# A change to a kernel

A Trainium2 kernel in raw Bass. Each change is traced through the code before it is run; then its result is given, and at the end why.

## The inputs

The reference program's inputs, by name, type and shape:

~~~text
x: float32 [32, 128, 128]
ctx_1024: float32 [32, 128, 128]
L0_xattn_Wg: float32 [128, 8]
L0_xattn_bg: float32 [8]
L0_xattn_W1: float32 [8, 128, 512]
L0_xattn_b1: float32 [8, 512]
L0_xattn_W2: float32 [8, 512, 128]
L0_xattn_b2: float32 [8, 128]
L0_ffn_Wg: float32 [16, 128]
L0_ffn_W1: float32 [16, 128, 128]
L0_ffn_b1: float32 [16, 128]
L0_ffn_W2: float32 [16, 128, 128]
L0_ffn_b2: float32 [16, 128]
L0_ffn_W3: float32 [16, 128, 128]
L0_ffn_b3: float32 [16, 128]
L1_xattn_Wq: float32 [128, 128]
L1_xattn_Wk: float32 [128, 128]
L1_xattn_Wv: float32 [128, 128]
L1_xattn_bv: float32 [128]
L1_xattn_Wo: float32 [128, 128]
L1_xattn_bo: float32 [128]
L1_ffn_ln_gamma: float32 [128]
L1_ffn_ln_beta: float32 [128]
L1_ffn_fc1_q: int32 [128, 512]
L1_ffn_fc1_scales: float32 [1, 512]
L1_ffn_fc1_bias: float32 [512]
L1_ffn_fc2_q: int32 [512, 128]
L1_ffn_fc2_scales: float32 [4, 128]
L1_ffn_fc2_bias: float32 [128]
~~~

## The kernel

This version passes the check below. Parts that the changes do not touch are left out, as marked.

~~~python
import numpy as np
import concourse.bass as bass
from concourse import mybir
from contextlib import ExitStack
F32 = mybir.dt.float32
F32R = mybir.dt.float32r
BF16 = mybir.dt.bfloat16
F16 = mybir.dt.float16
I32 = mybir.dt.int32
U32 = mybir.dt.uint32
ALU = mybir.AluOpType
ACT = mybir.ActivationFunctionType
AX = mybir.AxisListType.X
P = 128
NB = 8
BT = 512
NT = BT // P
# ... lines 18 to 20 left out
BH = NB // NH2
# ... lines 22 to 33 left out
RB = P + EB
NH, HD = 16, 8
HG = 4
SG = NH // HG
MASKED = -1e30
STEPS = NB * SG
# ... lines 40 to 42 left out
def build(nc, x, ctxT, first, early, c_kv, c_ones, a_w1, a_w2, b_w1, b_w3, b_w2, late, b_b2, c_w, d_fc1, d_fc2, d_scales, out):
    with ExitStack() as ctx:
        def sb(name, shape, dt=F32):
            return ctx.enter_context(nc.sbuf_tensor(name, shape, dt))
        def sem(name):
            return ctx.enter_context(nc.semaphore(name))
# ... lines 49 to 51 left out
        tr_ps = ctx.enter_context(nc.psum_tensor("tr_ps", [P, BT], F32))
        xt_a = nc.dram_tensor("a_tokens", (TH * P, P), F32, kind="Internal").ap()
        xs_a = nc.dram_tensor("a_slots", (GA * BT, P), F32, kind="Internal").ap()
        ys_a = [nc.dram_tensor(f"a_rows{h}", (GA * BT, P), F32, kind="Internal").ap() for h in range(NH2)]
        xt_b = [nc.dram_tensor(f"b_tokens{h}", (TH * P, RB), F32, kind="Internal").ap() for h in range(NH2)]
        ys_b = [nc.dram_tensor(f"b_rows{h}", (GB * BT, P), F32, kind="Internal").ap() for h in range(NH2)]
        brow = nc.dram_tensor("bias_rows", (3, EA * FA + EA * P), BF16, kind="Internal").ap()
        brow2 = nc.dram_tensor("bias_rows2", (3, 2 * EB * P), BF16, kind="Internal").ap()
        k_half = nc.dram_tensor("k_halves", (2, NB * P, BT), F32, kind="Internal").ap()
        k_img = nc.dram_tensor("k_strips", (STEPS * P, BT), F32, kind="Internal").ap()
        v_img = nc.dram_tensor("v_rows", (NB * P, VW), F32, kind="Internal").ap()
        nought = nc.dram_tensor("nought", (P, NT * BT), F32, kind="Internal").ap()
        X = sb("X", [P, NB * BT])
# ... lines 65 to 122 left out
        KDS, KPS, QPS = 3, 3, 4
        kdiag = [part(region1, k, NT * BT, NT, BT) for k in range(KDS)]
        qdiag = [part(region1, KDS + k, NT * BT, NT, BT) for k in range(2)]
# ... lines 126 to 135 left out
        qs = hl
# ... lines 137 to 143 left out
        nmpad = cpad[:, BT:2 * BT].rearrange("p (b h r) -> p b h r", b=NT, h=HG)
# ... lines 145 to 150 left out
        negmax = sb("negmax", [P, 2, NT, HG])
        nm16 = sb("nm16", [P, 2, NT, HG], BF16)
        rden = sb("rden", [P, NT, HG])
        b2b = sb("b2b", [EB, P])
        combT = xnt[0:EB, :]
        BIASW = (AW + 2 * BW + EA * P) // P
        biasr, io128 = zb[:, 0, 0:BIASW], zb[:, 0, BIASW:BIASW + P]
        biasq = zb[:, 0, BIASW + P:3 * BIASW + P].rearrange("p (k w) -> p k w", k=2)
        bias16 = zb[:, 1, 0:2 * BIASW].bitcast(BF16)[:, 0:3 * BIASW].rearrange("p (k w) -> p k w", k=3)
        gates = sb("gates", [P, NH2, 2, TH])
        gap = sb("gap", [P, NH2, TH])
        idx_a = sb("idx_a", [P, NH2, 2, TH], I32)
        idx_b = sb("idx_b", [P, NH2, 2, TH], I32)
        eid_a = sb("eid_a", [P, NH2, GA * NT], I32)
        eid_b = sb("eid_b", [P, NH2, GA * NT], I32)
        idx_sa = sb("idx_sa", [P, GA * NT], I32)
        idx_sb = sb("idx_sb", [P, NH2, GB * NT], I32)
        gsel = sb("gsel", [P, NH2, GB * NT, NG])
        w4 = sb("w4", [P, 3, NT, EG])
        wbs = spread(wide[:, 0, 0, P:P + EB], [RB, TH], [1, EB])
        small = sb("small", [P, 4, GA * NT])
        wtmp = small[:, 2:4].rearrange("p k n -> p (k n)")[:, 0:NT * EG * NG]
        mx8 = raw[:, 1, 0:8 * TH].rearrange("p (t k) -> p t k", t=TH)
        in_first, in_late = sem("in_first"), sem("in_late")
        in_ctx, in_x = [sem(f"in_ctx{k}") for k in range(BH + 1)], [sem(f"in_x{k}") for k in range(BH + 1)]
        in_raw = [sem(f"in_raw{k}") for k in range(4)]
        in_aside = sem("in_aside")
        consts, const_step = sem("consts"), sem("const_step")
        raw_hi, raw_lo = sem("raw_hi"), [sem(f"raw_lo{k}") for k in range(2)]
        bias_split, bias_out, bias_in = sem("bias_split"), sem("bias_out"), sem("bias_in")
        biased = sem("biased")
        logits_a, exp_in, exp_done = sem("logits_a"), sem("exp_in"), sem("exp_done")
        chosen, counted, idx_ready, eid_ready = sem("chosen"), sem("counted"), sem("idx_ready"), sem("eid_ready")
        dve = sem("dve")
        cleared = sem("cleared")
        filled_a = sem("filled_a")
        tab_a, tab_b = sem("tab_a"), [sem(f"tab_b{h}") for h in range(NH2)]
        hots, inv_mm, slots_ready = sem("hots"), sem("inv_mm"), sem("slots_ready")
        w_sel, row_a = sem("w_sel"), sem("row_a")
        var_s, rstd_s, xn_a, nb_ready = sem("var_s"), sem("rstd_s"), sem("xn_a"), sem("nb_ready")
        scat = sem("scat")
        x_ld, x_got = ([sem(f"{n}{k}") for k in range(3)] for n in ("x_ld", "x_got"))
        y_st = [sem(f"y_st{k}") for k in range(2)]
        y_ld = [sem(f"y_ld{k}") for k in range(2)]
        s_xT, s_xh, s_xl = sem("s_xT"), sem("s_xh"), sem("s_xl")
        a_up, a_relu, a_hT, a_hh, a_hl, a_down, a_y = (sem(n) for n in (
            "a_up", "a_relu", "a_hT", "a_hh", "a_hl", "a_down", "a_y"))
        a_yc, b_yc = sem("a_yc"), sem("b_yc")
        a_sum = sem("a_sum")
        b_z1, b_up, b_sg, b_sw, b_hb, b_hT, b_hh, b_hl, b_down, b_y = (sem(n) for n in (
            "b_z1", "b_up", "b_sg", "b_sw", "b_hb", "b_hT", "b_hh", "b_hl", "b_down", "b_y"))
        r_xn, r_fwd, r_xTf, r_logits, r_scores, r_sgm = (sem(n) for n in (
            "r_xn", "r_fwd", "r_xTf", "r_logits", "r_scores", "r_sgm"))
        wts_ready, b2_T, b2_comb, b2_done, b2_sum = (sem(n) for n in ("wts_ready", "b2_T", "b2_comb", "b2_done", "b2_sum"))
        b_sum = sem("b_sum")
# ... lines 206 to 212 stand in the diff
        xT_done, xTh_ready, xTl_ready = sem("xT_done"), sem("xTh_ready"), sem("xTl_ready")
# ... lines 214 to 220 stand in the diff
        dequant, beta_done = sem("dequant"), sem("beta_done")
        d_up, d_hf, d_hh, d_hl, d_down = (sem(n) for n in ("d_up", "d_hf", "d_hh", "d_hl", "d_down"))
        NA, NBT = NH2 * SA, NH2 * SB
        first_a = [h * SA + g * NT for h in range(NH2) for g in range(GA)]
        first_b = [h * SB + g * NT for h in range(NH2) for g in range(GB)]
        QA, QB = len(first_a), len(first_b)
        def group_a(n):
            h, T = divmod(n, SA)
            return h * GA + T // NT, T % NT
        def group_b(m):
            h, T = divmod(m, SB)
            return h * GB + T // NT, T % NT
        def pair_of(group, n):
            g, j = group(n)
            return 2 * g + j // 2, j % 2
        def ends_pair(n, S):
            T = n % S
            return T % 2 == 1 or T == S - 1
        CMB = ((7, 11, 16, 21), (7, 11, 15, 19))
        STT = ((8, 12, 17, 22), (8, 12, 16, 20))
        APP = ((10, 14, 19, 23), (9, 13, 17, 21))
        FWD = ((12, 16, 21, 25), (11, 15, 19, 23))
        LOG = ((13, 17, 22, 26), (12, 16, 20, 24))
        SGM, GRP, MSK, PRE, TOP, POS, WTS, HOT, EID, INV, SLT = (
            (26, 24), (27, 25), (28, 25), (28, 26), (31, 26), (29, 28), (33, 29), (34, 30), (37, 33), (36, 32), (38, 33))
        CH, PAIRS = 4, 8
        ESC = 2
        KVB = (6, 7, 0, 1, 2, 3, 4, 5)
        KAT, VAT = [3 * i + 4 for i in range(NB)], [3 * i + 5 for i in range(NB)]
        B2A, B2B = (0, 2, 4, 6), (1, 3, 5, 7)
        CMB2 = (4, 7, 10, 13)
        def blk(i, p, shift):
            return (i * 2 + (p + shift + NB)) % NB
        def at(stage, i, p, per_block, count):
            return i * (2 * per_block) + ((stage * NB + p) * per_block + count)
        C0 = STAGE_C * NB
        def mm3(dst, wh, wl, xh, xl, start=True, stop=True):
            nc.tensor.matmul(dst, wh, xh, start=start, stop=False)
            nc.tensor.matmul(dst, wh, xl, start=False, stop=False)
            return nc.tensor.matmul(dst, wl, xh, start=False, stop=stop)
        class Chain:
            def __init__(self, eng):
                self.eng, self.base, self.n, self.per = eng, 0, 0, 10 ** 6
            def begin(self, i, p, per_block, start):
                self.per, self.n = per_block, 0
                self.base = i * (2 * per_block) + (start + p * per_block)
            def __call__(self, ins):
                ins.then_inc(dve, 1)
                self.n += 1
                self.eng.wait_ge(dve, self.base + self.n)
            def end(self):
                assert self.n == self.per, (self.n, self.per)
        raw_src = []
        for e in range(EA):
# ... lines 275 to 279 left out
        for src, wh, wl in ((b_w1, bw1h, bw1l), (b_w3, bw3h, bw3l)):
            for q in range(EB // EQ):
                raw_src.append((src[:, q * BT:(q + 1) * BT], wh[:, q * BT:(q + 1) * BT], wl[:, q * BT:(q + 1) * BT]))
# ... lines 283 to 314 left out
        HT = BH * BT
        block = ctx.enter_context(nc.Block())
        @block.sync
        def _(sp):
# ... lines 319 to 322 left out
            def load_raw(k):
# ... lines 324 to 326 left out
                dst = raw_ring[raw_slot(k)][:, 0:raw_src[k][0].shape[1]]
                sp.dma_start(dst if k < NRAW_C else dst.bitcast(I32), raw_src[k][0]).then_inc(in_raw[raw_slot(k)], 16)
            def fill_a(g0, g1):
                src = spread(sg[:, 1, :], [0, (g1 - g0) * NT], [1, P])
                rows = xs_a[g0 * BT:g1 * BT, :]
                sp.dma_start(rows.rearrange("(p j) d -> p j d", p=P), src).then_inc(filled_a, 16)
# ... lines 333 to 358 left out
            sp.dma_start(k_img.rearrange("(n r) c -> n r c", r=4 * HD)[:, 3 * HD:, :],
                         bass.AP(c_ones.tensor, c_ones.offset, [[0, STEPS * HG], [BT, HD], [1, BT]])).then_inc(k_done, 16)
# ... lines 361 to 373 left out
            def store_kv(i):
                b = KVB[i]
                rows = slice(b * P, (b + 1) * P)
                sp.wait_ge(kv_lo, 2 * i + 2)
                sp.dma_start(k_half[0, rows, :], k_hi[i % 2].bitcast(F32)).then_inc(k_st[i % 2], 16)
                sp.dma_start(k_half[1, rows, :], k_lo[i % 2].bitcast(F32)).then_inc(k_st[i % 2], 16)
                sp.dma_start(v_img[rows, :], v_out).then_inc(v_st, 16)
            def lay_k(i):
                b = KVB[i]
                sp.wait_ge(k_st[i % 2], 32 * (i // 2 + 1))
                for r in range(3):
                    dst = k_img[b * SG * P:(b + 1) * SG * P, :].rearrange("(n r) c -> n r c", r=4 * HD)
                    src = k_half[r // 2, b * P:(b + 1) * P, :].rearrange("(n r) c -> n r c", r=HD)
                    sp.dma_start(dst[:, r * HD:(r + 1) * HD, :], src).then_inc(k_done, 16)
            def load_kd(s):
# ... lines 389 to 391 left out
                for h in range(HG):
                    sp.dma_start(kdiag[k][32 * h:32 * h + 32, :, h * P:(h + 1) * P].bitcast(F32),
                                 k_img[s * P + 32 * h:s * P + 32 * h + 32, :].rearrange("r (b c) -> r b c", b=NT)).then_inc(kd_ld[k], 16)
            def load_kp(s):
                if s >= KPS:
                    sp.wait_ge(c_s2, NT * (s - KPS + 1))
                sp.dma_start(kp[s % KPS].bitcast(F32), k_img[s * P:(s + 1) * P, :]).then_inc(kp_ld[s % KPS], 16)
            def load_tail():
                sp.wait_ge(b_sum, NB - 1)
                sp.dma_start(scales[:], d_scales.rearrange("p (k n) -> p k n", k=2)).then_inc(in_aside, 16)
                load_raw(NRAW_C)
                load_raw(NRAW_C + 1)
            def load_v(b):
                if b >= 2:
                    sp.wait_ge(c_pv, NT * SG * (b - 1))
                sp.dma_start(vals[:, b % 2, 0:VW], v_img[b * P:(b + 1) * P, :]).then_inc(v_ld[b % 2], 16)
            def store_rows(q):
                if q < QA:
                    sp.wait_ge(a_y, 2 * q + 2)
                    h, g = divmod(q, GA)
                    dst = ys_a[h][g * BT:(g + 1) * BT, :]
                else:
                    sp.wait_ge(b_y, 2 * (q - QA) + 2)
                    h, g = divmod(q - QA, GB)
                    dst = ys_b[h][g * BT:(g + 1) * BT, :]
                sp.dma_start(dst.rearrange("(p j) d -> p (j d)", j=NT), yo[:, q % 2, :]).then_inc(y_st[q % 2], 16)
            sp.wait_ge(slots_ready, 1)
            for i in (2, 3):
                load_ctx(i)
            sp.wait_ge(filled_a, 80)
            sp.dma_start(wkv, c_kv).then_inc(in_late, 16)
            nraw = NRAW_A + 2
            for q in range(QA + QB):
                if GA <= q + 2 < QA:
                    load_slots(q + 2)
                store_rows(q)
                for i in range(NB):
                    if 4 * q < VAT[i] + 2 <= 4 * q + 4:
                        store_kv(i)
                        if i + 4 < NB:
                            load_ctx(i + 4)
                        if i:
                            lay_k(i - 1)
                if q == GA - 3:
                    lay_k(NB - 1)
                if q == QA + 1:
                    for k in range(KDS + 2):
                        sp.dma_start(region1[:, k * NT * BT:(k + 1) * NT * BT].bitcast(F32), nought).then_inc(diag_clear, 16)
                if q == QA + GB:
                    sp.wait_ge(diag_clear, 16 * (KDS + 2))
                    sp.wait_ge(k_done, 16 + 48 * NB)
                    for k in range(3):
                        load_kd(k)
                        load_kp(k)
                while nraw < NRAW_B and split_step(nraw - 2) < 4 * q + 4:
                    load_raw(nraw)
                    nraw += 1
                if q == QA + GB + 3:
                    sp.wait_ge(slots_ready, 3)
                    load_raw(NRAW_B)
            sp.wait_ge(w_sel, QB)
            sp.wait_ge(b_up, NBT)
# ... lines 454 to 468 stand in the diff
                    load_kp(tau + 2)
                if tau % SG == 2 and 2 <= tau // SG + 1 < NB:
                    load_v(tau // SG + 1)
                if tau == 18:
                    load_tail()
            for b in range(NB):
                sp.wait_ge(x_updated, STAGE_D * NB + 2 + b)
                sp.dma_start(out[b * BT:(b + 1) * BT, :].rearrange("(t p) d -> p t d", p=P),
                             X[:, b * BT:(b + 1) * BT].rearrange("p (t d) -> p t d", t=NT)).then_inc(stored, 16)
            sp.wait_ge(stored, 16 * NB)
        @block.gpsimd
        def _(pool):
            g = nc.gpsimd
            n = 0
            def step(ins):
                nonlocal n
                ins.then_inc(const_step, 1)
                n += 1
                pool.wait_ge(const_step, n)
            g.memset(mhalf[:], -0.5)
            step(g.memset(ident[:], 0.0))
            step(g.affine_select(out=ident[:], in_=ident[:], compare_op=ALU.not_equal, fill=1.0, base=0,
                                 pattern=[[-1, P]], channel_multiplier=1))
            step(g.memset(lower[:], 1.0))
            step(g.memset(upper[:], 1.0))
            step(g.affine_select(out=lower[:], in_=lower[:], compare_op=ALU.is_gt, fill=0.0, base=0,
                                 pattern=[[1, EA], [-1, EA]], channel_multiplier=0))
            step(g.affine_select(out=upper[:], in_=upper[:], compare_op=ALU.is_ge, fill=0.0, base=0,
                                 pattern=[[-1, EA], [1, EA]], channel_multiplier=0))
            g.memset(ones16[:], 1.0)
            step(g.memset(before16[:], 1.0))
            step(g.affine_select(out=before16[:], in_=before16[:], compare_op=ALU.is_gt, fill=0.0, base=0,
                                 pattern=[[1, P]], channel_multiplier=-1))
            g.memset(veps[:], 1.0).then_inc(consts, 1)
            g.memset(brows[:].bitcast(F32), 0.0).then_inc(cleared, 1)
            step(g.memset(reset[:], 1.0))
            g.memset(reset[:].rearrange("p (t e) -> p t e", e=EB)[:, :, 0:1], 0.0)
            step(g.memset(maskq[:], 0.0))
            step(g.affine_select(out=maskq[:], in_=maskq[:], compare_op=ALU.is_gt, fill=MASKED, base=0,
                                 pattern=[[-1, P]], channel_multiplier=1))
            g.memset(maskq[0:1, 0:1], 0.0).then_inc(consts, 1)
            def power(b, count):
                t0 = (b % BH) * NT
                pool.wait_ge(var_s, count)
                g.tensor_tensor(rstds[:, t0:t0 + NT], vepss[:, t0:t0 + NT], mhalf[:, 0, :], ALU.pow).then_inc(rstd_s, 1)
            def split_low(k):
                _, wh, wl = raw_src[k]
                pool.wait_ge(raw_hi, k + 1)
                g.tensor_tensor(wl, raw_view(k), wh.bitcast(F32), ALU.subtract).then_inc(raw_lo[lo_engine(k)], 1)
            def scatter_a(b, lo=0, hi=2 * NT):
                i = b % BH
                if b == BH and lo == 0:
                    pool.wait_ge(idx_ready, 2)
                    pool.wait_ge(filled_a, 64)
# ... lines 523 to 528 left out
            def gather_slots(q):
# ... lines 530 to 540 left out
                for j in range(tiles_of(q)):
                    if q < GA:
                        src, rows, w = xt_a, idx_sa[:, q * NT + j:q * NT + j + 1], P
                    else:
                        h, gq = divmod(q - QA, GB)
                        src, rows, w = xt_b[h], idx_sb[:, h, gq * NT + j:gq * NT + j + 1], RB
                    g.indirect_dma_start(xr[:, q % 3, j * RB:j * RB + w], None, src,
                                         bass.IndirectOffsetOnAxis(ap=rows.bitcast(U32), axis=0)).then_inc(x_got[q % 3], 16)
            def gather(ys, idx, b):
                h, i = divmod(b, BH)
                for j in range(NT):
                    for k in range(2):
                        t = i * NT + j
                        g.indirect_dma_start(yg[:, b % 2, k, j * P:(j + 1) * P], None, ys[h],
                                             bass.IndirectOffsetOnAxis(ap=idx[:, h, k, t:t + 1].bitcast(U32), axis=0)
                                             ).then_inc(y_ld[b % 2], 16)
# ... lines 557 to 565 left out
            def gather_b(b, lo=0, hi=2 * NT):
# ... lines 567 to 570 left out
                for jk in range(lo, hi):
                    j, k = divmod(jk, 2)
                    t = i * NT + j
                    g.indirect_dma_start(yg[:, b % 2, k, j * P:(j + 1) * P], None, ys_b[h],
                                         bass.IndirectOffsetOnAxis(ap=idx_b[:, h, k, t:t + 1].bitcast(U32), axis=0)
                                         ).then_inc(y_ld[b % 2], 16)
# ... lines 577 to 606 left out
            gather_slots(7)
            scatter_a(6, 0, 4)
            gather_slots(8)
            scatter_a(6, 4, 8)
            gather_slots(9)
            scatter_a(7)
            gather_a(0)
            gather_a(1)
            power(0, NB + 1)
            gather_a(2)
            power(1, NB + 2)
            gather_a(3)
            power(2, NB + 3)
            power(3, NB + 4)
            for q in range(QA, QA + 3):
                gather_slots(q)
            gather_a(4)
            gather_slots(QA + 3)
            gather_a(5)
            power(4, NB + 5)
            gather_slots(QA + 4)
            gather_a(6)
            power(5, NB + 6)
            gather_slots(QA + 5)
            gather_a(7)
            power(6, NB + 7)
            gather_slots(QA + 6)
            power(7, NB + 8)
            for q in range(QA + 7, QA + GB):
                gather_slots(q)
            for q in range(QA + GB, QA + GB + 3):
                gather_slots(q)
            rows_b_landed(0)
            gather_b(0)
            gather_b(1)
            gather_slots(QA + GB + 3)
            gather_b(2)
            gather_slots(QA + GB + 4)
            gather_b(3)
            for q in range(QA + GB + 5, QA + QB):
                gather_slots(q)
            pool.wait_ge(a_down, NA)
            g.memset(flat(place).bitcast(F32), 0.0).then_inc(c_sel, 1)
            pool.wait_ge(c_sel, 1)
            heads = ident[:].rearrange("p (h d) -> p h d", d=HD)
            for which, copies in enumerate(((0, 2), (1,))):
                rows = place[:, which].rearrange("p g (j r) -> p (g j) r", j=HG)
                for r in copies:
                    g.tensor_copy(rows[:, :, r * HD:(r + 1) * HD], heads).then_inc(c_sel, 1)
            pool.wait_ge(var_ready, 1)
            g.tensor_tensor(rstd[:], veps[:], mhalf[:], ALU.pow).then_inc(rstd_ready, 1)
            pool.wait_ge(w_sel, QB)
            g.memset(vals[:, :, VW:], 0.0).then_inc(c_sel, 1)
            def mask_keys(s, b):
# ... lines 661 to 671 stand in the diff
                b = (tau + 7) // SG
                if tau % SG == 1 and 1 <= b <= NB:
                    pool.wait_ge(var_ready, C0 + b + 1)
                    g.tensor_tensor(rstd[:], veps[:], mhalf[:], ALU.pow).then_inc(rstd_ready, 1)
                    pool.wait_ge(rstd_ready, C0 + b + 1)
                if -4 <= tau < 12:
                    if tau == -4:
                        rows_b_landed(1)
                    i = (tau + 4) % SG
                    gather_b(BH + (tau + 4) // SG, 2 * i, 2 * i + 2)
            def rstd_step(stage, i, p):
                pool.wait_ge(var_ready, at(stage, i, p, 1, 2))
                g.tensor_tensor(rstd[:], veps[:], mhalf[:], ALU.pow).then_inc(rstd_ready, 1)
            with pool.Fori(0, NB // 2) as i:
                for p in range(2):
                    rstd_step(STAGE_D, i, p)
        def ln_stats(eng, link, off):
            for t in range(NT):
                ins = nc.vector.bn_stats(st[:, t, :], X[:, bass.ds(off + t * P, P)])
            link(ins)
            nc.vector.memset(carry[:], 0.0)
            for t in range(NT):
                ins = nc.vector.bn_aggr(mv[:, t, :], st[:, t, :])
            link(ins)
            link(nc.vector.tensor_scalar_add(veps[:, 0, :], mv[:, :, 1], EPS))
            nc.vector.scalar_tensor_tensor(veps[:, 1, :], veps[:, 0, :], EPS, mv[:, :, 1],
                                           op0=ALU.mult, op1=ALU.add).then_inc(var_ready, 1)
        def ln_apply(off, twice=0):
            for t in range(NT):
                ins = nc.vector.tensor_scalar(xnt[:, t * P:(t + 1) * P], X[:, bass.ds(off + t * P, P)],
                                              mv[:, t, 0:1], rstd[:, twice, t:t + 1], ALU.subtract, ALU.mult)
            ins.then_inc(xn_ready, 1)
        def write_back(eng, stage, i, p):
            eng.wait_ge(back_done, at(stage, i, p, 1, 1))
            xs = X[:, bass.ds(blk(i, p, -1) * BT, BT)]
            nc.vector.tensor_tensor(xs, xs, tr_ps[:], ALU.add).then_inc(x_updated, 1)
            eng.wait_ge(x_updated, at(stage, i, p, 1, 1))
        def apply_next(eng, stage, i, p, twice=0):
            eng.wait_ge(rstd_ready, at(stage, i, p, 1, 2))
            ln_apply(blk(i, p, 1) * BT, twice)
        def low_next(eng, stage, i, p):
            eng.wait_ge(xTh_ready, at(stage, i, p, 1, 2))
            nc.vector.tensor_tensor(xTl[:, 1 - p, :], tr_ps[:], xTh[:, 1 - p, :].bitcast(F32),
                                    ALU.subtract).then_inc(xTl_ready, 1)
        def high_next(eng, stage, i, p):
            eng.wait_ge(xT_done, at(stage, i, p, 1, 2))
            nc.scalar.activation(xTh[:, 1 - p, :], tr_ps[:], ACT.Copy).then_inc(xTh_ready, 1)
        @block.vector
        def _(eng):
            v = nc.vector
            link = Chain(eng)
            eng.sem_inc(x_updated, 1)
            eng.sem_inc(acc_ready, 1)
            eng.sem_inc(d_hl, 2)
# ... lines 726 to 742 left out
            def rank_of(vals, T, E, r1, r2, dst):
# ... lines 744 to 752 left out
                link(v.tensor_reduce(dst, a1, AX, ALU.add))
# ... lines 754 to 810 left out
            def inverted(part, n, dst):
                eng.wait_ge(inv_mm, CH * (part + 1))
                v.tensor_copy(dst, cb_ps[:, 2 * P:2 * P + n]).then_inc(slots_ready, 1)
# ... lines 814 to 858 left out
            def apply_rows(b, dst, pitch):
                for t in range(NT):
                    tt = (b % BH) * NT + t
                    ins = v.tensor_scalar(dst[:, t * pitch:t * pitch + P], X[:, b * BT + t * P:b * BT + (t + 1) * P],
# ... lines 863 to 869 left out
            def shifts(b, n=1):
                t0 = (b % BH) * NT
                tiles = slice(t0, t0 + n * NT)
# ... lines 873 to 902 left out
            def combine_a(b):
                h, i = divmod(b, BH)
                eng.wait_ge(y_ld[b % 2], 16 * 2 * NT * (b // 2 + 1))
# ... lines 906 to 915 left out
            def combine_b(b):
                eng.wait_ge(y_ld[b % 2], 16 * 2 * NT * (NB // 2 + b // 2 + 1))
# ... lines 918 to 1000 left out
            def rows_out(q, j, pair, copied, count, done):
# ... lines 1002 to 1004 left out
                dst = yo[:, q % 2, (j - odd) * P:(j + 1) * P].rearrange("p (t d) -> p t d", t=odd + 1)
                v.tensor_tensor(dst, dst, yv[:, 0:odd + 1, 0, :], ALU.add).then_inc(done, 1)
# ... lines 1007 to 1043 left out
            for n in range(NA):
# ... lines 1045 to 1052 left out
                if h == 0:
# ... lines 1054 to 1071 left out
                    for i in range(NB):
# ... lines 1073 to 1075 left out
                        if T == VAT[i] + 1:
# ... lines 1077 to 1079 left out
                            dst = v_out.rearrange("p (n d) -> p n d", d=HD + 1)[:, :, 0:HD]
                            v.tensor_copy(dst, cb_ps[:].rearrange("p (n d) -> p n d", d=HD)).then_inc(kv_lo, 1)
# ... lines 1082 to 1090 left out
            def gate_b(m):
# ... lines 1092 to 1098 left out
                for e in range(ESC, EG):
                    es = slice(e * P, (e + 1) * P)
                    ins = v.scalar_tensor_tensor(zb[:, m % 2, es], hid_ps[1 + m % 2][:, es], w4[:, (QA + q) % 3, j, e:e + 1],
                                                 sg[:, m % 2, es], op0=ALU.mult, op1=ALU.mult)
                ins.then_inc(b_hb, 1)
            def low_b(m):
                eng.wait_ge(b_hh, m + 1)
                if m >= 2:
                    eng.wait_ge(b_down, m - 1)
                v.tensor_tensor(hl[:, m % 2, :], hid_ps[3][:], hh[:, m % 2, :].bitcast(F32), ALU.subtract).then_inc(b_hl, 1)
            def out_b(m):
                q, j = group_b(m)
                if ends_pair(m, SB):
                    rows_out(QA + q, j, pair_of(group_b, m)[0], b_yc, pair_of(group_b, m)[0] + 1, b_y)
            eng.wait_ge(a_down, NA)
            x_low(QA)
            gate_b(0)
            for m in range(NBT):
                h, T = divmod(m, SB)
                if m + 1 == SB:
                    x_low(QA + GB)
                if m + 1 < NBT:
                    gate_b(m + 1)
                low_b(m)
                if m:
                    out_b(m - 1)
                q, j = group_b(m)
                if j == 0 and q + 1 < QB and q + 1 != GB:
                    x_low(QA + q + 1)
                if T in B2B:
                    add_b2(h * BH + B2B.index(T))
                if h == 0:
                    background(1, T)
                else:
                    if T in CMB2:
                        combine_b(CMB2.index(T))
                    if T == 16:
                        ln_stats(eng, link, 0)
                    if T == 19:
                        eng.wait_ge(rstd_ready, 1)
                        ln_apply(0)
                    if T == 22:
                        split_low(NRAW_B)
            out_b(NBT - 1)
            def max_of(s, b):
                eng.wait_ge(c_s1, NT * s + b + 1)
                if b == 0 and s >= 2:
                    eng.wait_ge(c_nm, s - 1)
                v.tensor_reduce(negmax[:, s % 2, b, :], hid_ps[b % 2][:].rearrange("p (i k) -> p i k", i=HG), AX, ALU.max,
                                negate=True).then_inc(c_max, 1)
            def split_max(s):
                eng.wait_ge(c_max, NT * s + NT)
                if s:
                    eng.wait_ge(c_nmt, s)
                link(v.tensor_copy(nm16[:, s % 2], negmax[:, s % 2]))
                v.tensor_copy(nmpad[:, :, :, 3 * HD], nm16[:, s % 2])
                v.tensor_tensor(nmpad[:, :, :, 3 * HD + 1], negmax[:, s % 2], nm16[:, s % 2], ALU.subtract).then_inc(c_nm, 1)
# ... lines 1156 to 1162 stand in the diff
                if s:
                    eng.wait_ge(c_norm, s)
                rows = tr_ps[:].rearrange("p (b i r) -> p b i r", b=NT, i=HG)
                link(v.reciprocal(rden[:], rows[:, :, :, HD]))
                dst = spread(att[:, (s // SG) % 2, (s % SG) * HG * HD:], [P, NT], [HD, HG], [1, HD])
                v.tensor_tensor(dst, rows[:, :, :, 0:HD], spread(rden[:], [HG, NT], [1, HG], [0, HD]),
                                ALU.mult).then_inc(c_norm, 1)
            eng.wait_ge(b_up, NBT)
            eng.wait_ge(b_down, NBT)
            link(v.memset(cpad[:, BT:2 * BT], 0.0))
            eng.wait_ge(xTh_ready, C0 + 1)
            v.tensor_tensor(xTl[:, 0, :], tr_ps[:], xTh[:, 0, :].bitcast(F32), ALU.subtract).then_inc(xTl_ready, 1)
            eng.wait_ge(bv_done, 1)
            v.tensor_tensor(bo, bo, y_ps[0][:, 0:1], ALU.add).then_inc(bv_done, 1)
            for tau in range(-5, STEPS + 3):
                if 0 <= tau + 2 < STEPS:
                    max_of(tau + 2, 0)
                if 0 <= tau + 1 < STEPS:
                    shift_queries(tau + 1)
                if 0 <= tau + 2 < STEPS:
                    max_of(tau + 2, 1)
                if 0 <= tau + 2 < STEPS:
                    max_of(tau + 2, 2)
                if 0 <= tau - 1 < STEPS:
                    normalise(tau - 1)
                if 0 <= tau + 2 < STEPS:
                    max_of(tau + 2, 3)
                    split_max(tau + 2)
                if tau % SG == 0:
                    b = tau // SG + 2
                    if 1 <= b <= NB:
                        ln_stats(eng, link, (b % NB) * BT)
                if tau % SG == 1:
                    b = (tau - 5) // SG
                    if 0 <= b < NB:
                        eng.wait_ge(c_ah, b + 1)
                        v.tensor_tensor(al, tr_ps[:], ah.bitcast(F32), ALU.subtract).then_inc(c_al, 1)
                    b = (tau + 7) // SG
                    if 1 <= b < NB:
                        eng.wait_ge(rstd_ready, C0 + b + 1)
                        ln_apply(b * BT)
                if tau % SG == 2:
                    b = (tau + 6) // SG
                    if 1 <= b < NB:
                        eng.wait_ge(xTh_ready, C0 + b + 1)
                        v.tensor_tensor(xTl[:, b % 2, :], tr_ps[:], xTh[:, b % 2, :].bitcast(F32),
                                        ALU.subtract).then_inc(xTl_ready, 1)
                    b = tau // SG + BH
                    if BH <= b < NB:
                        combine_b(b)
                if tau % SG == 3:
                    b = (tau - 7) // SG
                    if 0 <= b < NB - 1:
                        eng.wait_ge(back_done, C0 + b + 2)
                        xs = X[:, b * BT:(b + 1) * BT]
# ... lines 1218 to 1269 left out
        def _(eng):
# ... lines 1271 to 1327 left out
            def rows_half(q, j, pair, down, count, copied):
# ... lines 1329 to 1333 left out
                dst = yo[:, q % 2, (j - odd) * P:(j + 1) * P].rearrange("p (t d) -> p t d", t=odd + 1)
                a.activation(dst, yv[:, 0:odd + 1, 1, :], ACT.Copy).then_inc(copied, 1)
# ... lines 1336 to 1393 left out
            def gate(m):
# ... lines 1395 to 1401 left out
                for e in range(ESC):
                    es = slice(e * P, (e + 1) * P)
# ... lines 1404 to 1446 left out
            def weights(s, b):
                eng.wait_ge(c_s2, NT * s + b + 1)
# ... lines 1449 to 1451 left out
            for tau in range(-5, STEPS + 3):
                if 0 <= tau < STEPS:
                    weights(tau, 0)
                    weights(tau, 1)
                if 0 <= tau - 1 < STEPS:
# ... lines 1457 to 1460 left out
                if 0 <= tau + 4 < STEPS:
                    eng.wait_ge(c_plq, tau + 5)
                    if tau >= 0:
                        eng.wait_ge(c_qs, tau + 1)
                    a.activation(qp[(tau + 4) % QPS], cb_ps[:], ACT.Copy).then_inc(c_qp, 1)
                if 0 <= tau < STEPS:
# ... lines 1467 to 1504 left out
        def _(eng):
# ... lines 1506 to 1516 left out
            def logits(h):
                for k in range(TH):
# ... lines 1519 to 1523 left out
                    src = ctx2 if h else X[:, HT:]
                    ins = t.matmul(y_ps[h][:, c:c + EA], src[:, k * P:(k + 1) * P], wga[:], start=True, stop=True)
# ... lines 1526 to 1563 left out
            def up_a(n):
# ... lines 1565 to 1571 left out
                e, z, js = ex_a[q][j], hid_ps[n % 2][:], slice(j * P, (j + 1) * P)
# ... lines 1573 to 1576 left out
            def turn_a(n):
# ... lines 1578 to 1580 left out
                for c in range(CA):
                    cs = slice(c * P, (c + 1) * P)
                    ins = t.transpose(hid_ps[2 + n % 2][:, cs], zb[:, n % 2, cs], ident[:])
                ins.then_inc(a_hT, 1)
            def down_a(n):
# ... lines 1586 to 1591 left out
                for c in range(CA):
                    cs = slice(c * P, (c + 1) * P)
# ... lines 1594 to 1598 left out
            def background(h, T):
                for i in range(BH):
                    b = h * BH + i
                    if T == FWD[h][i]:
# ... lines 1603 to 1611 left out
                        for k in range(NT):
                            ks = slice(k * P, (k + 1) * P)
# ... lines 1614 to 1636 left out
            for n in range(NA):
# ... lines 1638 to 1648 left out
                for i in range(NB if h == 0 else 0):
# ... lines 1650 to 1659 left out
                    if T == VAT[i]:
                        eng.wait_ge(kv_lo, 2 * i + 1)
                        for k in range(NT):
                            ks = slice(k * P, (k + 1) * P)
# ... lines 1664 to 1670 left out
            def up_b(m):
# ... lines 1672 to 1678 left out
                e, js, r = ex_b[q][j], slice(j * P, (j + 1) * P), (QA + q) % 2
# ... lines 1680 to 1691 left out
            def turn_b(m):
# ... lines 1693 to 1695 left out
                for e in range(EG):
                    es = slice(e * P, (e + 1) * P)
                    ins = t.transpose(hid_ps[3][:, es], zb[:, m % 2, es], ident[:])
                ins.then_inc(b_hT, 1)
            def down_b(m):
# ... lines 1701 to 1709 left out
                for e in range(EG):
                    es = slice(e * P, (e + 1) * P)
# ... lines 1712 to 1716 left out
            eng.wait_ge(raw_lo[0], lo_count(NRAW_B - 1))
            eng.wait_ge(a_relu, NA)
            eng.wait_ge(a_hl, NA)
            slots_T(QA)
            up_b(0)
            for m in range(NBT):
                h, T = divmod(m, SB)
                if m + 1 == SB:
                    slots_T(QA + GB)
                if m + 1 < NBT:
                    up_b(m + 1)
                turn_b(m)
                if m:
                    down_b(m - 1)
                q, j = group_b(m)
                if j == 0 and q + 1 < QB and q + 1 != GB:
                    slots_T(QA + q + 1)
                if T in B2A:
                    i = B2A.index(T)
                    b = h * BH + i
                    eng.wait_ge(wts_ready, h + 1)
                    if i:
                        eng.wait_ge(b2_sum, b)
                    else:
                        eng.wait_ge(slots_ready, h + 2)
                    for k in range(NT):
                        ks = slice(k * P, (k + 1) * P)
                        ins = t.transpose(cb_ps[0:EB, ks], wide[:, i, k, P:P + EB], ident[:])
                    ins.then_inc(b2_T, 1)
                if T in B2B:
                    b = h * BH + B2B.index(T)
                    eng.wait_ge(b2_comb, b + 1)
                    for k in range(NT):
                        ks = slice(k * P, (k + 1) * P)
                        ins = t.matmul(cb_ps[:, ks], combT[:, ks], b2b[:], start=True, stop=True)
                    ins.then_inc(b2_done, 1)
                if h == 0:
                    background(1, T)
            down_b(NBT - 1)
            eng.wait_ge(xn_ready, C0 + 1)
            eng.wait_ge(s_xl, QA + QB)
            fwd()
            def place_heads(s):
                g = s % SG
                t.matmul(cb_ps[:], place[:, 0, g, :], headh, start=True, stop=False)
                t.matmul(cb_ps[:], place[:, 1, g, :], headl, start=False, stop=True).then_inc(c_plq, 1)
            def scores(s, b):
                if b == 0:
                    eng.wait_ge(c_qp, s + 1)
                    eng.wait_ge(kd_ld[s % KDS], 64 * (s // KDS + 1))
                if NT * s + b >= 2:
                    eng.wait_ge(c_max, NT * s + b - 1)
                t.matmul(hid_ps[b % 2][:], ident16[:], spread(maskq[:], [0, HG], [1, P]), start=True, stop=False)
                t.matmul(hid_ps[b % 2][:], qp[s % QPS][:, b * P:(b + 1) * P], kdiag[s % KDS][:, b, :],
# ... lines 1771 to 1777 stand in the diff
                s2 = hid_ps[2 + b % 2]
                t.matmul(s2[:], kp[s % KPS][:, b * P:(b + 1) * P], qdiag[s % 2][:, b, :], start=True, stop=True).then_inc(c_s2, 1)
            def weigh_values(s, b):
                eng.wait_ge(c_mask, NT * s + b + 1)
                if b == 0:
                    if s:
                        eng.wait_ge(c_osb, s)
                    if s % SG == 0:
                        eng.wait_ge(v_ld[(s // SG) % 2], 16 * (s // SG // 2 + 1))
                for h in range(HG):
                    c = (b * NH + (s % SG) * HG + h) * (HD + 1)
                    ins = t.matmul(y_ps[0][32 * h:32 * h + 32, b * P:(b + 1) * P], vals[:, (s // SG) % 2, c:c + 32],
                                   prob[b][:, h * P:(h + 1) * P], start=True, stop=True)
                ins.then_inc(c_pv, 1)
            def last_block_use(tau):
                if tau % SG == 1 and 0 <= (tau - 5) // SG < NB:
                    eng.wait_ge(c_al, (tau - 5) // SG + 1)
                if tau % SG == 2 and 1 <= (tau + 6) // SG < NB:
                    eng.wait_ge(xTl_ready, C0 + (tau + 6) // SG + 1)
                if tau % SG == 3 and 0 <= (tau - 7) // SG < NB - 1:
                    eng.wait_ge(x_updated, C0 + (tau - 7) // SG + 2)
            eng.wait_ge(raw_lo[0], lo_count(NRAW_B))
            eng.wait_ge(c_sel, 5)
            eng.wait_ge(xTl_ready, C0 + 1)
            eng.wait_ge(b_y, 2 * QB)
            t.matmul(y_ps[0][:, 0:1], raw[:, raw_slot(NRAW_B), P:2 * P], bv, start=True, stop=True).then_inc(bv_done, 1)
            for tau in range(-5, STEPS + 3):
                if 0 <= tau + 2 < STEPS:
                    scores(tau + 2, 0)
                if 0 <= tau < STEPS:
                    scores_T(tau, 0)
                if 0 <= tau - 1 < STEPS:
                    weigh_values(tau - 1, 2)
                if 0 <= tau + 1 < STEPS:
                    eng.wait_ge(c_nm, tau + 2)
                    if tau - 2 >= 0:
                        eng.wait_ge(c_norm, tau - 1)
                    last_block_use(tau - 1)
                    for b in range(NT):
                        ins = t.transpose(tr_ps[:, b * P:(b + 1) * P], nmpad[:, b].rearrange("p h r -> p (h r)"), ident[:])
                    ins.then_inc(c_nmt, 1)
                if 0 <= tau + 2 < STEPS:
                    scores(tau + 2, 1)
                if 0 <= tau < STEPS:
                    scores_T(tau, 1)
                if 0 <= tau - 1 < STEPS:
                    weigh_values(tau - 1, 3)
                if 0 <= tau + 4 < STEPS:
                    if tau >= -3:
                        eng.wait_ge(c_qp, tau + 4)
                    if tau % SG == 0:
                        eng.wait_ge(c_ql, tau // SG + 2)
                    if tau == 26:
                        eng.wait_ge(dequant, 4)
                    place_heads(tau + 4)
                if 0 <= tau + 2 < STEPS:
                    scores(tau + 2, 2)
                if 0 <= tau < STEPS:
                    scores_T(tau, 2)
                    weigh_values(tau, 0)
                if 0 <= tau - 1 < STEPS:
                    eng.wait_ge(c_osb, tau)
                    eng.wait_ge(c_qs, min(tau + 2, STEPS))
                    if tau + 1 >= STEPS:
# ... lines 1842 to 1846 left out
                if 0 <= tau + 2 < STEPS:
                    scores(tau + 2, 3)
                if 0 <= tau < STEPS:
                    scores_T(tau, 3)
                    weigh_values(tau, 1)
                if tau % SG == 1:
                    b = (tau - 5) // SG
                    if 0 <= b < NB:
                        eng.wait_ge(c_norm, min(tau, STEPS))
# ... lines 1856 to 1858 left out
                if tau == 25:
                    eng.wait_ge(c_qp, tau + 5)
# ... lines 1861 to 1864 left out
                if tau % SG == 2:
# ... lines 1866 to 1874 left out
                    if 0 <= b < NB:
                        eng.wait_ge(c_al, b + 1)
                        if tau + 5 <= STEPS:
                            eng.wait_ge(c_ql, min((tau + 4) // SG, NB))
                        mm3(y_ps[1][:], wch[:, 1, :], wcl[:, 1, :], ah, al).then_inc(c_wo, 1)
                if tau % SG == 3:
# ... lines 1881 to 1886 left out
                    if 0 <= b < NB:
# ... lines 1888 to 1890 left out
                        if b:
                            eng.wait_ge(c_plq, SG * b)
# ... lines 1893 to 1960 left out
~~~

## The check

Each version is built for the chip and then run in the instruction-level simulator with its race detector on. The run must end, and the outputs must be finite and agree with the reference within bounds. A version can fail by a data race, a semaphore race, a deadlock, NaN or inf, wrong values, a read of memory that it has not written, or a refusal by the build. The simulator fills memory that was never written with NaN and refuses most reads of bytes that still belong to an earlier tile.

## Change 1, to the kernel above

~~~diff
--- before.py
+++ after.py
@@ -206,7 +206,6 @@
         diag_clear = sem("diag_clear")
         kv_mm, kv_hi, kv_lo, v_st, k_done = (sem(n) for n in ("kv_mm", "kv_hi", "kv_lo", "v_st", "k_done"))
         k_st = [sem(f"k_st{k}") for k in range(2)]
-        q_ld = [sem(f"q_ld{k}") for k in range(2)]
         kd_ld, kp_ld = ([sem(f"{n}{k}") for k in range(3)] for n in ("kd_ld", "kp_ld"))
         v_ld = [sem(f"v_ld{k}") for k in range(2)]
         var_ready, rstd_ready, xn_ready = sem("var_ready"), sem("rstd_ready"), sem("xn_ready")
@@ -214,7 +213,7 @@
         acc_ready, back_done, x_updated = sem("acc_ready"), sem("back_done"), sem("x_updated")
         stored = sem("stored")
         c_pq, c_qh, c_ql, c_sel, bv_done = (sem(n) for n in ("c_pq", "c_qh", "c_ql", "c_sel", "bv_done"))
-        c_plq, c_qp, c_mask = (sem(n) for n in ("c_plq", "c_qp", "c_mask"))
+        c_plq, c_qp, c_qd, c_mask = (sem(n) for n in ("c_plq", "c_qp", "c_qd", "c_mask"))
         c_s1, c_max, c_nm, c_nmt, c_qs = (sem(n) for n in ("c_s1", "c_max", "c_nm", "c_nmt", "c_qs"))
         c_s2, c_exp, c_pv, c_osb, c_rows, c_norm = (sem(n) for n in ("c_s2", "c_exp", "c_pv", "c_osb", "c_rows", "c_norm"))
         c_ot, c_ah, c_al, c_wo = (sem(n) for n in ("c_ot", "c_ah", "c_al", "c_wo"))
@@ -454,15 +453,6 @@
             load_v(0)
             load_v(1)
             for tau in range(-2, STEPS):
-                if 0 <= tau + 1 < STEPS:
-                    s = tau + 1
-                    sp.wait_ge(c_qs, s + 1)
-                    if s >= 2:
-                        sp.wait_ge(c_s2, NT * (s - 1))
-                    for h in range(HG):
-                        rows = slice(32 * h, 32 * h + 32)
-                        sp.dma_start(qdiag[s % 2][rows, :, h * P:(h + 1) * P].bitcast(F32),
-                                     qs[rows, s % 2, :].bitcast(F32).rearrange("p (b k) -> p b k", b=NT)).then_inc(q_ld[s % 2], 16)
                 if KDS <= tau + 4 < STEPS:
                     load_kd(tau + 4)
                 if KPS <= tau + 2 < STEPS:
@@ -661,11 +651,27 @@
                 pool.wait_ge(c_exp, NT * s + b + 1)
                 g.affine_select(out=prob[b], in_=prob[b], compare_op=ALU.is_gt, fill=0.0, base=1,
                                 pattern=[[0, HG], [P, P]], channel_multiplier=-(P + 1)).then_inc(c_mask, 1)
+            def strips(dst, src):
+                for h in range(HG):
+                    rows = slice(32 * h, 32 * h + 32)
+                    ins = g.tensor_copy(dst[rows, :, h * P:(h + 1) * P], src[rows, :].rearrange("p (b k) -> p b k", b=NT))
+                return ins
             pool.wait_ge(c_sel, 5)
             pool.wait_ge(rstd_ready, 1)
             for tau in range(-5, STEPS):
                 if tau >= 0:
                     mask_keys(tau, 0)
+                if 0 <= tau + 1 < STEPS:
+                    if tau <= 12:
+                        b, i = BH + (tau + 3) // SG, (tau + 3) % SG
+                        pool.wait_ge(y_ld[b % 2], 16 * (2 * NT * (NB // 2 + b // 2) + 2 * i + 2))
+                    if tau >= 0:
+                        pool.wait_ge(c_mask, NT * tau + 1)
+                    pool.wait_ge(c_qs, tau + 2)
+                    if tau >= 1:
+                        pool.wait_ge(c_s2, NT * tau)
+                    strips(qdiag[(tau + 1) % 2], qs[:, (tau + 1) % 2, :]).then_inc(c_qd, 1)
+                    pool.wait_ge(c_qd, tau + 2)
                 if tau >= 0:
                     for b in range(1, NT):
                         mask_keys(tau, b)
@@ -1156,7 +1162,7 @@
             def shift_queries(s):
                 eng.wait_ge(c_nmt, s + 1)
                 if s >= 2:
-                    eng.wait_ge(q_ld[s % 2], 64 * (s // 2))
+                    eng.wait_ge(c_qd, s - 1)
                 v.tensor_tensor(qs[:, s % 2, :], qp[s % QPS].bitcast(F32), tr_ps[:], ALU.add).then_inc(c_qs, 1)
             def normalise(s):
                 eng.wait_ge(c_rows, s + 1)
@@ -1771,7 +1777,7 @@
                          start=False, stop=True).then_inc(c_s1, 1)
             def scores_T(s, b):
                 if b == 0:
-                    eng.wait_ge(q_ld[s % 2], 64 * (s // 2 + 1))
+                    eng.wait_ge(c_qd, s + 1)
                     eng.wait_ge(kp_ld[s % KPS], 16 * (s // KPS + 1))
                 if NT * s + b >= 2:
                     eng.wait_ge(c_exp, NT * s + b - 1)
~~~

### Trace

1. The diff, hunk by hunk.
 - Semaphores: `q_ld` (two) goes and one `c_qd` comes.
 - SP loop: four DMAs per step from `qs[rows, s % 2, :]` into the strips of `qdiag[s % 2]` go, with their waits on `c_qs` and `c_s2`.
 - Pool: `strips` does the same with four `g.tensor_copy`, placed between `mask_keys(tau, 0)` and the other masks, with waits on `y_ld`, `c_mask`, `c_qs`, `c_s2` and `c_qd`.
 - Vector: `shift_queries` waits `c_qd >= s - 1`.
 - PE: `scores_T` waits `c_qd >= s + 1`.
 - No tile, size or PSUM bank changes.

2. Constants: `NH=16, HG=4` give `SG=4`. `NB=8` gives `STEPS=32`. The two-entry `CMB` tables and `range(NH2)` give `NH2=2`, so `BH=4`. `NT=4`.

3. Is any use of `q_ld` left? The printed uses were the SP increment, the Vector wait and the PE wait, and all three are rewritten. Left-out lines cannot be checked.

4. Are the operands legal? `qs[:, k, :]` is [128, 512]. `src[rows, :]` rearranged is [32, 4, 128], and `dst[rows, :, h*P:(h+1)*P]` of a [128, 4, 512] view is [32, 4, 128]. Start partitions are 0, 32, 64 and 96, equal on both sides, so data stays in its own lanes and each Q7 core serves its own 16 partitions. `hl` and `region1` were DMA ends, so both are SBUF, and the GPSIMD ban on PSUM is not met. The old code bitcast both ends to F32 from what `shift_queries` writes for matmul use. The copy now reads and writes that matmul type, which `g.tensor_copy(rows[...], heads)` already writes into `place`. The value is a float copied unchanged.

5. Only the `h = 3` copy carries the increment. Can the copies for `h = 0..2` be unfinished when it fires? The Trainium skill's GPSIMD page says every core receives every instruction, takes N+1 only after its own share of N, and an instruction completes when all eight cores are done, writes landed. Cores 0 to 5 must finish their shares of the earlier copies before answering for the fourth. That increment therefore covers all four. Between the four copies there is no dependency: partitions are disjoint.

6. Counts of `c_qd`. Pool trip `tau` fills step `tau + 1` and brings the count to `tau + 2`: trip -1 gives 1, trip 0 gives 2, trip 30 gives 32. Trip 31 fails `0 <= tau + 1 < STEPS`. PE `scores_T(0,0)` waits 1, `scores_T(15,0)` waits 16 and `scores_T(31,0)` waits 32. Each is exactly its own fill. The only incrementer is Pool, so no different increment can meet a wait.

7. Can `qs` be overwritten under the copy? `shift_queries(2)` writes slot 0 last read by `strips` for step 0, which ends at count 1, and the wait is `s - 1 = 1`. For `s = 17` it is 16, the fill of step 15. For `s = 31` it is 30, the fill of step 29. In the other direction, Pool waits `c_qs >= tau + 2`, the increment of `shift_queries(tau + 1)`. Both ends close.

8. Can `qdiag` be overwritten while PE reads it? At `tau = 1` the fill of step 2 goes to slot 0, last read by the four `scores_T(0, b)`. The wait is `c_s2 >= 4`, which is all four. At `tau = 30` step 31 takes slot 1 after 120, the end of `scores_T(29, 3)`. At `tau = -1` and `0` neither slot has a reader yet.

9. The clearing DMAs into `region1` cover `qdiag` too. SP used to wait `diag_clear` before its own copies, while Pool never waits it. Is the first Pool write ordered after the zeros? SP runs `sp.wait_ge(diag_clear, 16 * (KDS + 2))` before `load_kd(0)`. PE `scores(0, 0)` waits `kd_ld[0] >= 64`, then increments `c_s1`. `max_of` waits that and raises `c_max`, `split_max` raises `c_nm`, the PE transposes raise `c_nmt`, `shift_queries(0)` waits it and raises `c_qs`, which Pool awaits. The chain starts after the full 80, so the zeros have landed. The off-diagonal bytes are still those zeros, since the strips touch only diagonal columns.

10. The new `y_ld` wait, a partial count on a DMA semaphore: can it be met early or never? `tau = -1`: `b = 4 + 2//4 = 4`, `i = 2`, value `16 * (8 * (4 + 2) + 6)`. Pool has issued, for block 4, `jk` 0..5 in trips -4, -3 and -2, six gathers, above 8*6 earlier ones on that parity (four stage-A and two stage-B blocks). So the value equals everything issued. `tau = 0`: `i = 3`, eight gathers, issued through trip -1. `tau = 1`: `b = 5, i = 0`, two gathers from trip 0, on the other semaphore. `tau = 12`: `b = 4 + 15//4 = 7`, `i = 3`, issued in trip 11. Never more than issued, and never with a later DMA in flight on that semaphore, so the shared-semaphore hazard of the DMA page does not arise.

11. The `c_mask` wait at `tau >= 0` is `4*tau + 1`, the count left by `mask_keys(tau, 0)` just before. It closes at once.

12. Does the fill placed before masks 1..3 close a cycle? Pool trip 0: mask (0,0) needs `c_exp 1`, from `scores_T(0,0)`, which needs `c_qd 1` from Pool trip -1. Then `c_qs 2` needs `shift_queries(1)`: Vector trip 0, behind `max_of(2,0)` (PE `scores(2,0)`, first in its trip) and `c_nmt 2`. PE reaches that transpose after `scores_T(0,0)`; `weigh_values(-1, 2)` is skipped. None needs masks (0,1..3). Middle trip 15: the transpose sits behind `weigh_values(14, 2)`, needing `c_mask 59`, and Pool ended trip 14 at 60. `c_s2 60` is PE trip 14's `scores_T(14,3)`, before which stands `weigh_values(14,0)`, needing `c_mask 57`, given before the trip's fill. `weigh_values(14,1)` needs 58, given after the fill of step 15, whose `c_qs 16` comes from Vector trip 14 behind a transpose earlier in PE trip 14. Trip 30: `c_qs 32` likewise, `c_s2 120`. Trip 31 has masks only.

13. Pool's rstd step at `tau % 4 == 1` now follows the fill. Vector trip 1 waits `rstd_ready` late, after its own `shift_queries(2)`, and of Vector trip 1 Pool trip 1's fill needs only `c_qs 3`. At `tau = -3` there is no fill. `last_block_use(-2)` in PE trip -1 needs `xTl_ready C0 + 2`, given in Vector trip -2. Gathers for block 4 end in Pool trip -1 and `combine_b(4)` runs in Vector trip 2; for block 7, trips 11 and 14. No ring.

14. What did SP's removed waits protect besides? `load_kp` waits `c_s2` itself and `load_v` waits `c_pv`. `load_kd` has its guard in lines 389 to 391, left out. `load_tail` at `tau = 18` follows `load_kp(20)`, which waits `c_s2 72`. That is long after the PE read of raw slot `NRAW_B` for `bv_done`, and `b_sum` is waited explicitly. In trip 18 SP loses only the lead given by `c_qs 20`, while `c_s2 72` implies PE passed `scores(19, 3)`, hence `max_of(19, 1)` in Vector trip 17 and `combine_b(7)` of trip 14. The guard inside `load_raw` is left out too.

15. Later use of `hl` and `region1`: Pool's last read of `qs` and write of `qdiag[1]` come before `c_qd 32`, which PE awaits before `scores_T(31,0)`. Whatever was ordered after those matmuls is ordered after the copies.

16. Weighing: counts, directions and cross-engine order close. The riskiest new access is Pool's first write into `qdiag` after the zero DMAs, closed by SP's `diag_clear` wait through `kd_ld` and `c_qs`. The remaining risk lies in the unseen guard of `load_kd`, now lacking SP's `c_qs` wait beside it. The forecast is a pass.

Verdict before the run: it passes the check (chance of passing: 86 in 100).

### Result

The version passed the check. It also gave the right result on a Trainium2 chip.

## Why change 1 passed

A near version failed with a data race:

~~~text
RaceCondition: Serialization hazard (Pool instruction with Q7 core 2 reading SBUF partitions 32-47 then Pool instruction with Q7 core 0 reading SBUF partitions 32-47): the earlier instruction completes at semaphore $157 >= 864 and engine Pool has only waited for $157 >= 768 when the current instruction issues; two Q7 cores both reading, or both writing, the same 16 SBUF partitions at the same time can corrupt data and hang the Pool engine (seen on trn2 hardware). Make the Pool engine wait for the earlier instruction's completion before it issues the current one.
Earlier instruction:
[cut]
~~~

From that version to this one:

~~~diff
--- before.py
+++ after.py
@@ -663,4 +663,7 @@
                     mask_keys(tau, 0)
                 if 0 <= tau + 1 < STEPS:
+                    if tau <= 12:
+                        b, i = BH + (tau + 3) // SG, (tau + 3) % SG
+                        pool.wait_ge(y_ld[b % 2], 16 * (2 * NT * (NB // 2 + b // 2) + 2 * i + 2))
                     if tau >= 0:
                         pool.wait_ge(c_mask, NT * tau + 1)
~~~

The weak place is a Pool engine that mixes gathers over all partitions with copies starting at partition 32, 64 or 96. The rule comes from the message: two Q7 cores must not both read, or both write, the same 16 partitions without Pool waiting for the earlier instruction. Cores count from the operand's start, so a full-height access uses core 2 on partitions 32-47, while the `h = 1` copy in `strips` uses core 0 there.

The near version lacked `pool.wait_ge(y_ld[b % 2], 16 * (2 * NT * (NB // 2 + b // 2) + 2 * i + 2))`. At `tau = -1`, `b = 4` and `i = 2`, which gives 16 * (48 + 6) = 864, the very count in the message; 768 is 16 * 48, the count before block 4's gathers. The pair is likely a `gather_b` reading its `idx_b` column on partitions 32-47, then the `h = 1` copy reading `qs`. The added wait holds Pool until every gather issued so far has completed.

`pool.wait_ge(c_mask, NT * tau + 1)` does the same after `mask_keys(tau, 0)`, and `pool.wait_ge(c_qd, tau + 2)` keeps the later full-height masks and gathers behind the copies. Removing either of those is not run. The version passed on the chip.

The trace in hindsight. The outcome was right, but the deciding hazard was never named. Step 10 recounted 864 correctly yet asked only whether the wait is met early or never. Step 11 passed over `c_mask` likewise.

Step 4, "each Q7 core serves its own 16 partitions", is false: the copy starting at partition 32 runs on cores 0 and 1. Step 5, "Cores 0 to 5 must finish", is false: each 32-partition copy uses cores 0 and 1, so the same two do all four, and the single increment still covers them.

Step 16 ranks the `diag_clear` order riskiest; the near run points to the gathers. Steps 3, 14 and 16 met left-out lines; the pass settles their doubts about `q_ld` and the `load_kd` guard for the check.

To carry over. When copies on partition slices move from DMA to Pool, count Q7 cores from each operand's start partition, and check that Pool waits for completion between each slice access and any Pool gather or full-height instruction touching the same 16 partitions with another core, where both read or both write them.
